# A change to a kernel

A Trainium2 kernel in raw Bass. Each change is traced through the code before it is run; then its result is given, and at the end why.

## The inputs

From the reference program:

~~~python
kernel_name = 'mk_perceiver_d1_seqx_r8_eab2a7'
~~~

The reference program's inputs, by name, type and shape:

~~~text
x: float32 [1, 128, 512]
ctx_4096: float32 [1, 2048, 512]
L0_attn_w_qkv: float32 [6144, 512]
L0_attn_w_dense: float32 [512, 4096]
L0_ffn_W_gate: float16 [1792, 512]
L0_ffn_W_up: float16 [1792, 512]
L0_ffn_W_down: float16 [512, 1792]
~~~

## The kernel

This version passes the check below. Parts that the changes do not touch are left out, as marked.

~~~python
from contextlib import ExitStack
import concourse.bass as bass
from concourse import mybir
ALU = mybir.AluOpType
ACT = mybir.ActivationFunctionType
AX_X = mybir.AxisListType.X
F32 = mybir.dt.float32
F32R = mybir.dt.float32r
F16 = mybir.dt.float16
BF16 = mybir.dt.bfloat16
P = 128
TB = 4
RAW_SLOTS = 5
EARLY_SLOTS = 3
WT_SLOTS = 12
TP_BANKS = 3
WHOLE_SLOTS, TURN_SLOTS = 4, 8
TURN_LEAD, HIGH_LEAD, LOW_LEAD, DVE_LOW_LEAD, LATE_LEAD = 10, 8, 7, 7, 6
REFILL = 12
PREPARED = 12
ATT_SLOTS = 4
PLAIN, LATE_DENSE = 1, 3
LEAD = 3
WARM_UP, WARM_NORM, WARM_LAST = 7, 6, 9
CTX_SLOTS, SPLIT_ROWS = 6, 8
EPS = 1e-5
MASKED, LARGE = -1e30, 3e38
def plan_blocks(n_ctx, n_kv, n_q):
    fillers = [(kind, i) for i in range(n_kv) for kind in "kv"] + [("dense", i) for i in range(n_q)]
    blocks = [("ctx", i) for i in range(n_ctx)]
    for g in range(n_q):
        blocks += [fillers[g], ("q", g)]
    return blocks + fillers[n_q:]
def perceiver_layer_kernel(nc: bass.Bass, x, ctx_in, w_qkv, w_dense, w_gate, w_up, w_down, out):
    _, S, D = x.shape
    SK = ctx_in.shape[1]
    HD = w_dense.shape[1]
    M = w_gate.shape[0]
    DH = 128
    KVD = (w_qkv.shape[0] - HD) // 2
    KVH = KVD // DH
    G = HD // KVD
    BW = TB * P
    assert S == P and D == BW and G == TB and SK % BW == 0 and M % (2 * P) == 0
    SCALE = float(DH) ** -0.5
    NCTX, NKV, NQ = SK // BW, KVD // BW, HD // BW
    BLOCKS = plan_blocks(NCTX, NKV, NQ)
    NB = len(BLOCKS)
    EARLY_BLOCKS = RAW_SLOTS + EARLY_SLOTS
    NU = NB * TB
    NC = NCTX * TB
    last_unit = {k: b * TB + TB - 1 for b, k in enumerate(BLOCKS)}
    def whole_units(b):
        if BLOCKS[b][0] in ("ctx", "dense"):
            return 0
        return PLAIN
    whole = [u % TB < whole_units(u // TB) for u in range(NU)]
    dve_low = [BLOCKS[u // TB][0] == "dense" and
               (u % TB == TB - 1 or u % TB == TB - 2 and u // TB >= NB - LATE_DENSE and u // TB != NB - 2)
               for u in range(NU)]
    n_dve_low = [sum(dve_low[:u]) for u in range(NU)]
    is_ctx = [u < NC for u in range(NU)]
    n_turned = [u - NC for u in range(NU)]
    n_split = [sum(not w for w in whole[:u]) for u in range(NU)]
    n_low = [n - NC for n in n_split]
    n_pool_low = [n - d for n, d in zip(n_low, n_dve_low)]
    n_whole = [sum(whole[:u]) for u in range(NU)]
    whole_list = [u for u in range(NU) if whole[u]]
    split_units = [u for u in range(NU) if not whole[u]]
    NC_IN, NC_DN = D // P, M // P
    NF = -(-M // BW)
    with ExitStack() as ctx:
        def sb(name, shape, dt=F32):
            return ctx.enter_context(nc.sbuf_tensor(name, shape, dt))
        def sem(name):
            return ctx.enter_context(nc.semaphore(name))
        raw = sb("raw", [P, RAW_SLOTS, TB, BW])
        wt_hi = sb("wt_hi", [P, WT_SLOTS, BW], F32R)
        wt_lo = sb("wt_lo", [P, WT_SLOTS, BW], F32R)
        turned_whole = sb("turned_whole", [P, WHOLE_SLOTS, BW])
        turned_split = sb("turned_split", [P, TURN_SLOTS, BW])
        ffn_wt = sb("ffn_wt", [P, 3, NC_IN * M], F16)
        x_sb = sb("x_sb", [P, D])
        x1_sb = sb("x1_sb", [P, D])
        xn_sb = sb("xn_sb", [P, D])
        xT_hi = sb("xT_hi", [P, TB, P], F32R)
        xT_lo = sb("xT_lo", [P, TB, P], F32R)
        xT_full = sb("xT_full", [P, PLAIN, P])
        kT = sb("kT", [P, KVH, P])
        v_sb = sb("v_sb", [P, KVH, P])
        qk_sb = sb("qk_sb", [P, BW])
        qT = sb("qT", [P, G * P])
        p_sb = sb("p_sb", [P, G, P])
        pT = sb("pT", [P, G * P])
        o_sb = sb("o_sb", [P, G * P])
        aT_hi = sb("aT_hi", [P, ATT_SLOTS, TB, P], F32R)
        aT_lo = sb("aT_lo", [P, ATT_SLOTS, TB, P], F32R)
        warm = sb("warm", [P, BW], BF16)
        ident = sb("ident", [P, P])
        mask = sb("mask", [P, P])
        stats = sb("stats", [P, 3, 2, 6])
        x1_stats = sb("x1_stats", [P, 4, 6])
        row_sum = sb("row_sum", [P, 2])
        neg_mean = sb("neg_mean", [P, 2])
        x1_sum = sb("x1_sum", [P, 3])
        mv = sb("mv", [P, 3, 2])
        rstd = sb("rstd", [P, 3])
        var_eps = sb("var_eps", [P, 2])
        minus_half = sb("minus_half", [P, 1])
        x_max = sb("x_max", [P, NCTX])
        x_runmax = sb("x_runmax", [P, 2])
        x_negmax = sb("x_negmax", [P, 2])
        x_shrink = sb("x_shrink", [P, 1])
        x_sum = sb("x_sum", [P, NCTX])
        x_tot = sb("x_tot", [P, 2])
        x_scale = sb("x_scale", [P, 2])
        s_negmax = sb("s_negmax", [P, NQ, G])
        s_sum = sb("s_sum", [P, NQ, G])
        s_inv = sb("s_inv", [P, NQ, G])
        flat = ffn_wt[:].rearrange("p a b -> p (a b)").bitcast(F32)
        xp_sb = flat[:, 0:SK].rearrange("p (b n) -> p b n", b=NCTX)
        xpT_sb = flat[:, SK:2 * SK].rearrange("p (b n) -> p b n", b=NCTX)
        early = flat[:, 2 * SK:2 * SK + EARLY_SLOTS * TB * BW].rearrange("p (s t n) -> p s t n", s=EARLY_SLOTS, t=TB)
        def wt_slot(n):
            return n % CTX_SLOTS if n < NC else (n - NC) % WT_SLOTS
        spare = [t[:].rearrange("p a h t -> p (a h t)") for t in (aT_hi, aT_lo)]
        row_hi, row_lo = ([w[:, n, :] for n in range(CTX_SLOTS, WT_SLOTS)] + [t[:, n * BW:(n + 1) * BW] for n in range(2)]
                          for w, t in zip((wt_hi, wt_lo), spare))
        p_hi, p_lo = ([t[:, n * BW:(n + 1) * BW] for n in (2, 3)] for t in spare)
        assert len(row_hi) == SPLIT_ROWS and ATT_SLOTS * TB * P >= 4 * BW
        def split_tiles(b):
            return max(0, min(TB, SPLIT_ROWS - TB * b))
        def raw_slot(b):
            if b < EARLY_BLOCKS:
                return b, (raw[:, b] if b < RAW_SLOTS else early[:, b - RAW_SLOTS]), None
            s = (b - EARLY_BLOCKS) % RAW_SLOTS
            return s, raw[:, s], (b - EARLY_BLOCKS if b < EARLY_BLOCKS + RAW_SLOTS else b - RAW_SLOTS)
        def raw_count(b):
            before = raw_slot(b)[2]
            parts = 4 if b >= NCTX else 0 if b == 0 else 1
            return 16 * parts + (0 if before is None else raw_count(before))
        area = raw[:].rearrange("p s t n -> p (s t n)")
        last_slot = raw_slot(NB - 1)[0]
        tail_at = [n for k in range(RAW_SLOTS) if k != last_slot for n in range(k * TB, k * TB + TB)]
        def tail(n):
            return area[:, tail_at[n] * D:(tail_at[n] + 1) * D]
        x2_sb, out_sb = tail(0), tail(1)
        x3T_hi, x3T_lo = (tail(n)[:, 0:D // 2].bitcast(F16).rearrange("p (c t) -> p c t", c=TB) for n in (2, 3))
        silu_sb = [tail(4 + f) for f in range(NF)]
        h_sb = [tail(8 + f) for f in range(NF)]
        NH = NF - 1
        assert NC_DN + 2 * NH <= 2 * WT_SLOTS and 2 * NH <= WT_SLOTS
        down_w = [wt_hi[:, k] if k < WT_SLOTS else wt_lo[:, 2 * NH + k - WT_SLOTS] for k in range(NC_DN)]
        hT_hi, hT_lo = ([wt_lo[:, n0 + f] for f in range(NH)] + [xT[:].rearrange("p c t -> p (c t)")]
                        for n0, xT in ((0, xT_hi), (NH, xT_lo)))
        gate_w = ffn_wt[:, 0].rearrange("p (c m) -> p c m", c=NC_IN)
        up_w = ffn_wt[:, 1].rearrange("p (c m) -> p c m", c=NC_IN)
        down_f16 = ffn_wt[:, 2].rearrange("p (k n) -> p k n", k=NC_DN)
        bank = [ctx.enter_context(nc.psum_tensor(f"bank{i}", [P, BW], F32)) for i in range(8)]
        tp = bank[0:TP_BANKS]
        tp_of = [bank[5] if u == TB - 1 else tp[u % TP_BANKS] for u in range(NC)]
        x_scores = bank[3:3 + NCTX]
        x_early, x_late = bank[7], bank[3:6]
        norm_bank = [[bank[7], bank[6]], [bank[1], bank[6]], [bank[5], bank[6]]]
        LATE_PARTS = [slice(0, D // 2), slice(D // 2, 3 * D // 4), slice(3 * D // 4, D)]
        proj = bank[0:2]
        qkT_out, pT_out, scores, att_out, aT_out, dense = bank[2:8]
        dense_last = bank[0]
        raw_landed = [sem(f"raw_landed{i}") for i in range(EARLY_BLOCKS)]
# ... lines 170 to 186 left out
        norm_ready = sem("norm_ready")
        normT_ready = sem("normT_ready")
        normT_full_ready = sem("normT_full_ready")
        normT_hi_ready = sem("normT_hi_ready")
        normT_lo_ready = sem("normT_lo_ready")
        x_negmax_ready = sem("x_negmax_ready")
        x_exp_ready = sem("x_exp_ready")
# ... lines 194 to 225 left out
        def quadrant_src(kind, i, q):
            if kind == "dense":
                rows, q0 = w_dense, i * BW
            else:
                rows = {"q": w_qkv[0:HD], "k": w_qkv[HD:HD + KVD], "v": w_qkv[HD + KVD:]}[kind][i * BW:(i + 1) * BW]
                q0 = 0
            return rows[:, q0 + q * P:q0 + (q + 1) * P].rearrange("(j b) d -> b j d", b=32)
        def wait_unit_ready(eng, u):
            if is_ctx[u]:
                eng.wait_ge(lo_ready, u + 1)
            elif whole[u]:
                eng.wait_ge(unit_turned, n_turned[u] + 1)
            else:
                wait_low(eng, u)
        def wait_low(eng, u):
            if dve_low[u]:
                eng.wait_ge(dve_lo_ready, n_dve_low[u] + 1)
            else:
                eng.wait_ge(turned_lo_ready, n_pool_low[u] + 1)
        def turned(u):
            if whole[u]:
                return turned_whole[:, n_whole[u] % WHOLE_SLOTS, :]
            return turned_split[:, n_low[u] % TURN_SLOTS, :]
        def wait_turned_free(eng, u):
            if whole[u] and n_whole[u] >= WHOLE_SLOTS:
                eng.wait_ge(unit_used, whole_list[n_whole[u] - WHOLE_SLOTS] + 1)
            elif not whole[u] and n_low[u] >= TURN_SLOTS:
                wait_low(eng, split_units[n_split[u] - TURN_SLOTS])
        def wait_block_turned(eng, b):
            eng.wait_ge(unit_turned, n_turned[TB * b + TB - 1] + 1)
        PROJ = [k for k in BLOCKS if k[0] in "kvq"]
        QK = [k for k in PROJ if k[0] != "v"]
        COPY, XPOSE, SCORE, EXP, PROBS, VALUES, OUT = range(7)
        when = {}
        for k in PROJ:
            when[k, COPY], when[k, XPOSE] = last_unit[k] + 1, last_unit[k] + (2 if k == ("q", NQ - 1) else 3)
            if k[0] == "q":
                start = last_unit["dense", k[1]] - TB + 1
                when[k, SCORE] = when[k, XPOSE] + 2
                when[k, EXP] = when[k, SCORE] + 1
# ... lines 266 to 268 left out
        STEPS = range(NC, NU)
        def due(step, stage):
            return [k for k in PROJ if when.get((k, stage)) == step]
        def ahead(step, lead):
            return max(step + lead + 1, NC + PREPARED + (step - NC) * REFILL // 16)
        groups = [min(TB, NC_DN - TB * f) for f in range(NF)]
        gate_bank = [bank[i] for i in (0, 2, 4, 0)]
        up_bank = [bank[i] for i in (1, 3, 6, 1)]
        hT_bank = [bank[i] for i in (5, 2, 5, 2)]
        down_bank = [dense, bank[3]]
        block = ctx.enter_context(nc.Block())
        @block.sync
        def _(sp):
            for b, (kind, i) in enumerate(BLOCKS):
                slot, dst, old = raw_slot(b)
                if old is not None and old < NCTX:
                    sp.wait_ge(x_pv_done, old + 1 if old < NCTX - 1 else NCTX - 1 + len(LATE_PARTS))
                elif old is not None:
                    wait_block_turned(sp, old)
                if kind == "ctx":
                    src = ctx_in[0][i * BW:(i + 1) * BW].rearrange("(t p) n -> p t n", p=P)
                    if b == 0:
                        for t in range(TB):
                            sp.dma_start(dst[:, t, :], src[:, t, :]).then_inc(ctx0_landed[t], 16)
                    else:
                        sp.dma_start(dst, src).then_inc(raw_landed[slot], 16)
                    continue
                for q in (0, 2, 1, 3):
                    part = dst[32 * q:32 * q + 32].rearrange("p t n -> p (t n)").rearrange("p (j d) -> p j d", d=P)
                    sp.dma_start(part, quadrant_src(kind, i, q)).then_inc(raw_landed[slot], 16)
            sp.wait_ge(x_pv_done, NCTX - 1 + len(LATE_PARTS))
            wait_block_turned(sp, EARLY_BLOCKS - 1)
            sp.dma_start_transpose(gate_w, w_gate).then_inc(gate_landed, 16)
            sp.dma_start_transpose(up_w, w_up).then_inc(up_landed, 16)
            sp.dma_start_transpose(down_f16, w_down).then_inc(down_landed, 16)
            for n in range(2):
                s = slice(n * D // 2, (n + 1) * D // 2)
                sp.wait_ge(result_ready, n + 1)
                sp.dma_start(out[0][:, s], out_sb[:, s]).then_inc(out_stored, 16)
            sp.wait_ge(out_stored, 32)
        CONSTS = 5
        @block.gpsimd
        def _(pool):
            def inverse_root(k, var):
                pool.wait_ge(var_ready, k + 1)
                nc.gpsimd.tensor_tensor(rstd[:, k:k + 1], var, minus_half[:],
                                        ALU.pow).then_inc(rstd_ready, 1)
            nc.gpsimd.memset(minus_half[:], -0.5).then_inc(consts_ready, 1)
            nc.gpsimd.memset(ident[:], 0.0).then_inc(consts_ready, 1)
            nc.gpsimd.memset(mask[:], 0.0).then_inc(consts_ready, 1)
            pool.wait_ge(consts_ready, 3)
            nc.gpsimd.affine_select(out=ident[:], in_=ident[:], compare_op=ALU.not_equal, fill=1.0, base=0,
                                    pattern=[[-1, P]], channel_multiplier=1).then_inc(consts_ready, 1)
            nc.gpsimd.affine_select(out=mask[:], in_=mask[:], compare_op=ALU.is_ge, fill=MASKED, base=0,
                                    pattern=[[-1, P]], channel_multiplier=1).then_inc(consts_ready, 1)
            done = [NC]
            def lows_to(n):
                for u in range(done[0], min(n, NU)):
                    if not whole[u] and not dve_low[u]:
                        pool.wait_ge(turned_hi_ready, n_low[u] + 1)
                        nc.gpsimd.tensor_tensor(wt_lo[:, wt_slot(n_split[u]), :],
                                                turned(u),
                                                wt_hi[:, wt_slot(n_split[u]), :].bitcast(F32),
                                                ALU.subtract).then_inc(turned_lo_ready, 1)
                done[0] = max(done[0], min(n, NU))
            def split_row(r):
                b, t = divmod(r, TB)
                if b == 0:
                    pool.wait_ge(ctx0_landed[t], 16)
                else:
                    pool.wait_ge(raw_landed[b], raw_count(b))
                nc.gpsimd.tensor_copy(row_hi[r], raw[:, b, t, :]).then_inc(row_hi_ready, 1)
                pool.wait_ge(row_hi_ready, r + 1)
                nc.gpsimd.tensor_tensor(row_lo[r], raw[:, b, t, :], row_hi[r].bitcast(F32),
                                        ALU.subtract).then_inc(row_lo_ready, 1)
            pool.wait_ge(norm_ready, 2)
            for r in range(TB):
                split_row(r)
            inverse_root(0, var_eps[:, 0:1])
            for r in range(TB, SPLIT_ROWS):
                split_row(r)
            lows_to(NC + PREPARED - 2)
            inverse_root(1, var_eps[:, 1:2])
            for step in STEPS:
                lows_to(ahead(step, LOW_LEAD))
            inverse_root(2, mv[:, 2, 1:2])
        @block.tensor
        def _(pe):
            done = [0]
            def transposes_to(n):
                for u in range(done[0], min(n, NC)):
                    b, c = divmod(u, TB)
                    if c == 0:
                        pe.wait_ge(raw_landed[b], raw_count(b))
                    if u >= TP_BANKS:
                        pe.wait_ge(lo_ready, u - TP_BANKS + 1)
                    for t in range(TB):
                        last = nc.tensor.transpose(tp_of[u][:, t * P:(t + 1) * P],
                                                   raw[:, b, t, c * P:(c + 1) * P], ident[:])
                    last.then_inc(unit_transposed, 1)
                done[0] = max(done[0], min(n, NC))
            def warm_up(n, out):
                for _ in range(n):
                    nc.tensor.matmul(out[:], warm[:, 0:P], warm[:], start=True, stop=True)
            def transpose_row_tile(t):
                pe.wait_ge(ctx0_landed[t], 16)
                for c in range(TB):
                    n = (c % 2 * 2 + t % 2) * P
                    mm = nc.tensor.transpose(tp_of[t // 2 * 2 + c // 2][:, n:n + P], raw[:, 0, t, c * P:(c + 1) * P],
                                             ident[:])
                    if t % 2 and c % 2:
                        mm.then_inc(unit_transposed, 1)
            def first_block_piece(u):
                dst = x_scores[0][:, u // 2 * 2 * P:(u // 2 * 2 + 2) * P]
                pair = u % 2
                pe.wait_ge(normT_hi_ready, pair + 1)
                for ready, w in ((hi_ready, wt_hi), (lo_ready, wt_lo)):
                    pe.wait_ge(ready, u + 1)
                    for c in range(2):
                        nc.tensor.matmul(dst, xT_hi[:, 2 * pair + c, :], w[:, u, 2 * c * P:(2 * c + 2) * P],
                                         start=(u == 0 and c == 0 and w is wt_hi), stop=False)
            def first_block_low():
                for u in range(TB):
                    dst = x_scores[0][:, u // 2 * 2 * P:(u // 2 * 2 + 2) * P]
                    pair = u % 2
                    pe.wait_ge(normT_lo_ready, pair + 1)
                    for c in range(2):
                        mm = nc.tensor.matmul(dst, xT_lo[:, 2 * pair + c, :], wt_hi[:, u, 2 * c * P:(2 * c + 2) * P],
                                              start=False, stop=(u == TB - 1 and c == 1))
                    mm.then_inc(unit_used, 1)
            def transpose4(dst, tile_of, signal):
                for t in range(TB):
                    last = nc.tensor.transpose(dst[:, t * P:(t + 1) * P], tile_of(t), ident[:])
                last.then_inc(signal, 1)
            def transpose_norm(k):
                for n in range(2):
                    pe.wait_ge(norm_ready, 2 * k + n + 1)
                    for t in range(2):
                        last = nc.tensor.transpose(norm_bank[k][n][:, t * P:(t + 1) * P],
                                                   xn_sb[:, (2 * n + t) * P:(2 * n + t + 1) * P], ident[:])
                    last.then_inc(normT_ready, 1)
            def projection_left(n):
                kind, i = PROJ[n]
                if kind == "v":
                    pe.wait_ge(v_ready, i + 1)
                else:
                    pe.wait_ge(qk_copied, QK.index(PROJ[n]) + 1)
            def product(u):
                b, c = divmod(u, TB)
                kind, i = BLOCKS[b]
                if b == NB - 1:
                    if c == 0:
                        last_block(i % ATT_SLOTS)
                    return
                first, final = c == 0, c == TB - 1
                full, hi, lo, dst = None, xT_hi[:, c, :], xT_lo[:, c, :], None
                if kind == "ctx":
                    dst = x_scores[i]
                elif kind == "dense":
                    a, dst = i % ATT_SLOTS, dense
                    hi, lo = aT_hi[:, a, c, :], aT_lo[:, a, c, :]
                    first, final = first and i == 0, final and i == NQ - 1
                    if c == 0:
                        pe.wait_ge(aT_ready, i + 1)
                else:
                    n = PROJ.index((kind, i))
                    dst = proj[n % 2]
                    if whole[u]:
                        full = xT_full[:, c, :]
                    if c == 0 and n >= 2:
                        projection_left(n - 2)
                wait_unit_ready(pe, u)
                if whole[u]:
                    if b == NCTX and c == 0:
                        pe.wait_ge(normT_full_ready, 1)
                    nc.tensor.matmul(dst[:], full, turned(u),
                                     start=first, stop=False).then_inc(unit_used, 1)
                elif b == NCTX:
                    pe.wait_ge(normT_hi_ready, 2 + c // 2 + 1)
                    w_hi, w_lo = (w[:, wt_slot(n_split[u]), :] for w in (wt_hi, wt_lo))
                    nc.tensor.matmul(dst[:], hi, w_hi, start=first, stop=False)
                    nc.tensor.matmul(dst[:], hi, w_lo, start=False, stop=False)
                    if final:
                        for t in range(whole_units(b), TB):
                            pe.wait_ge(normT_lo_ready, 2 + t // 2 + 1)
                            w_hi = wt_hi[:, wt_slot(n_split[u - c + t]), :]
                            nc.tensor.matmul(dst[:], xT_lo[:, t, :], w_hi, start=False,
                                             stop=(t == TB - 1)).then_inc(unit_used, 1)
                else:
                    w_hi, w_lo = (w[:, wt_slot(n_split[u]), :] for w in (wt_hi, wt_lo))
                    nc.tensor.matmul(dst[:], hi, w_hi, start=first, stop=False)
                    nc.tensor.matmul(dst[:], hi, w_lo, start=False, stop=False)
                    nc.tensor.matmul(dst[:], lo, w_hi, start=False, stop=final).then_inc(unit_used, 1)
            def last_block(a):
                units = [TB * (NB - 1) + t for t in range(TB)]
                def operands(t, s):
                    at = wt_slot(n_split[units[t]])
                    return aT_hi[:, a, t, :], aT_lo[:, a, t, :], wt_hi[:, at, s], wt_lo[:, at, s]
                for n, dst in enumerate((dense, dense_last)):
                    s = slice(n * BW // 2, (n + 1) * BW // 2)
                    if n == 0:
                        pe.wait_ge(aT_hi_ready, NQ)
                    for t in range(TB):
                        if n == 0:
                            wait_unit_ready(pe, units[t])
                        hi, _, w_hi, w_lo = operands(t, s)
                        nc.tensor.matmul(dst[:, s], hi, w_hi, start=(n == 1 and t == 0), stop=False)
                        nc.tensor.matmul(dst[:, s], hi, w_lo, start=False, stop=False)
                    if n == 0:
                        pe.wait_ge(aT_ready, NQ)
                    for t in range(TB):
                        _, lo, w_hi, _ = operands(t, s)
                        mm = nc.tensor.matmul(dst[:, s], lo, w_hi, start=False, stop=(t == TB - 1))
                        if n == 1:
                            mm.then_inc(unit_used, 1)
                    if n == 0:
                        mm.then_inc(dense_half, 1)
            def transpose_x_probs(b):
                pe.wait_ge(x_exp_ready, b + 1)
                transpose4(x_scores[b], lambda t: xp_sb[:, b, t * P:(t + 1) * P], x_pT_ready)
            def early_values(b):
                pe.wait_ge(x_pT_copied, b + 1)
                n = split_tiles(b)
                for t in range(n):
                    pe.wait_ge(row_lo_ready, TB * b + t + 1)
                    for half in (row_hi, row_lo):
                        nc.tensor.matmul(x_early[:], p_hi[b][:, t * P:(t + 1) * P], half[TB * b + t],
                                         start=(b == 0 and t == 0 and half is row_hi), stop=False)
                for t in range(n, TB):
                    mm = nc.tensor.matmul(x_early[:], xpT_sb[:, b, t * P:(t + 1) * P], raw[:, b, t, :],
                                          start=False, stop=(b == NCTX - 2 and t == TB - 1))
                if n:
                    pe.wait_ge(x_pT_lo_ready, b + 1)
                for t in range(n):
                    mm = nc.tensor.matmul(x_early[:], p_lo[b][:, t * P:(t + 1) * P], row_hi[TB * b + t],
                                          start=False, stop=False)
                mm.then_inc(x_pv_done, 1)
            def late_values(b):
                pe.wait_ge(x_pT_copied, b + 1)
                for n, s in enumerate(LATE_PARTS):
                    for t in range(TB):
                        mm = nc.tensor.matmul(x_late[n][:, s], xpT_sb[:, b, t * P:(t + 1) * P], raw[:, b, t, s],
                                              start=(t == 0), stop=(t == TB - 1))
                    mm.then_inc(x_pv_done, 1)
            pe.wait_ge(warm_ready, 1)
            warm_up(WARM_UP, bank[4])
            pe.wait_ge(consts_ready, CONSTS)
            for t in range(2):
                transpose_row_tile(t)
# ... lines 518 to 525 left out
            for u in range(TB, NC):
                transposes_to(u + LEAD + 1 if u > TB else u + LEAD)
                product(u)
                if u >= NC - 2:
# ... lines 530 to 539 left out
            def transpose_qk(j):
                pe.wait_ge(qk_copied, j + 1)
                if j >= 1:
                    pe.wait_ge(qkT_ready, j)
                transpose4(qkT_out, lambda t: qk_sb[:, t * P:(t + 1) * P], qk_transposed)
            def score(g):
                pe.wait_ge(qkT_ready, QK.index(("q", g)) + 1)
                if g >= 1:
                    pe.wait_ge(negmax_ready, G * g)
                for h in range(G):
                    s = slice(h * P, (h + 1) * P)
                    mm = nc.tensor.matmul(scores[:, s], qT[:, s], kT[:, g, :], start=True, stop=True)
                mm.then_inc(scored, 1)
            def transpose_probs(g):
                pe.wait_ge(exp_ready, G * (g + 1))
                if g >= 1:
                    pe.wait_ge(pT_ready, g)
                transpose4(pT_out, lambda t: p_sb[:, t, :], p_transposed)
            def values(g):
                pe.wait_ge(pT_ready, g + 1)
                if g % TB == 0:
                    pe.wait_ge(v_ready, g // TB + 1)
                if g >= 1:
                    pe.wait_ge(o_ready, g)
                for h in range(G):
                    s = slice(h * P, (h + 1) * P)
                    mm = nc.tensor.matmul(att_out[:, s], pT[:, s], v_sb[:, g, :], start=True, stop=True)
                mm.then_inc(att_ready, 1)
            def transpose_out(g):
                pe.wait_ge(o_ready, g + 1)
                if g >= 1:
                    pe.wait_ge(aT_ready, g)
                transpose4(aT_out, lambda t: o_sb[:, t * P:(t + 1) * P], o_transposed)
# ... lines 573 to 589 left out
            def gate_up(f):
# ... lines 591 to 595 left out
                for w, dst, signal in ((gate_w, gate_bank[f], gate_ready), (up_w, up_bank[f], up_ready)):
                    if f == 0 and w is up_w:
                        pe.wait_ge(up_landed, 16)
                    for part in (x3T_hi, x3T_lo):
                        for c in range(TB):
                            if f == 0 and w is gate_w:
                                pe.wait_ge(normT_hi_ready if part is x3T_hi else normT_lo_ready, 4 + c // 2 + 1)
                            mm = nc.tensor.matmul(dst[:, 0:n], part[:, c, :], w[:, c, BW * f:BW * f + n],
                                                  start=(part is x3T_hi and c == 0),
                                                  stop=(part is x3T_lo and c == TB - 1))
                    mm.then_inc(signal, 1)
            def transpose_h(f):
                pe.wait_ge(h_ready, f + 1)
                if f >= 2:
                    pe.wait_ge(hT_lo_ready, f - 1)
                for t in range(groups[f]):
                    last = nc.tensor.transpose(hT_bank[f][:, t * P:(t + 1) * P], h_sb[f][:, t * P:(t + 1) * P], ident[:])
                last.then_inc(hT_ready, 1)
            def down(f):
                pe.wait_ge(hT_lo_ready, f + 1)
                last = f == NF - 1
                tiles = range(groups[f])
                for n, t in [(n, t) for n in range(2) for t in tiles] if last else [(n, t) for t in tiles for n in range(2)]:
                    k = 4 * f + t
                    s = slice(n * D // 2, (n + 1) * D // 2)
                    pe.wait_ge(down_w_ready, k + 1)
                    nc.tensor.matmul(down_bank[n][:, s], hT_hi[f][:, t * P:(t + 1) * P], down_w[k][:, s],
                                     start=(k == 0), stop=False)
                    mm = nc.tensor.matmul(down_bank[n][:, s], hT_lo[f][:, t * P:(t + 1) * P], down_w[k][:, s],
                                          start=False, stop=(k == NC_DN - 1))
                    if last and t == groups[f] - 1:
                        mm.then_inc(down_done, 1)
            for f in range(NF + 2):
                if f < NF:
                    gate_up(f)
                if 1 <= f <= NF:
                    transpose_h(f - 1)
                if f >= 2:
                    down(f - 2)
        @block.scalar
        def _(act):
            act.dma_start(x_sb[:], x[0]).then_inc(x_landed, 16)
            done, turned_done = [0], [NC]
            def highs_to(n):
                for u in range(done[0], min(n, NC)):
                    act.wait_ge(unit_transposed, u + 1)
                    if u >= CTX_SLOTS:
                        act.wait_ge(unit_used, u - CTX_SLOTS + 1)
                    nc.scalar.activation(wt_hi[:, wt_slot(u), :], tp_of[u][:], ACT.Copy).then_inc(hi_ready, 1)
                done[0] = max(done[0], min(n, NC))
            def turned_highs_to(n):
                for u in range(turned_done[0], min(n, NU)):
                    if not whole[u]:
                        act.wait_ge(unit_turned, n_turned[u] + 1)
                        if n_low[u] >= WT_SLOTS:
                            act.wait_ge(unit_used, split_units[n_split[u] - WT_SLOTS] + 1)
                        elif n_low[u] >= CTX_SLOTS:
                            act.wait_ge(x_pv_done, NCTX - 2)
                        else:
                            act.wait_ge(unit_used, NC)
                        nc.scalar.activation(wt_hi[:, wt_slot(n_split[u]), :], turned(u),
                                             ACT.Copy).then_inc(turned_hi_ready, 1)
                turned_done[0] = max(turned_done[0], min(n, NU))
            def norm_high(k, n, dst):
                act.wait_ge(normT_ready, 2 * k + n + 1)
                nc.scalar.activation(dst[:, 2 * n:2 * n + 2, :].rearrange("p c t -> p (c t)"),
                                     norm_bank[k][n][:, 0:2 * P], ACT.Copy).then_inc(normT_hi_ready, 1)
            highs_to(1)
            for n in range(2):
                norm_high(0, n, xT_hi)
            highs_to(2)
            for u in range(NC):
                highs_to(u + LEAD + 1)
            def x_exp(b, m):
                nc.scalar.activation(xp_sb[:, b, :], x_scores[b][:], ACT.Exp, bias=x_negmax[:, m:m + 1],
                                     scale=rstd[:, 0:1], accum_out=x_sum[:, b:b + 1]).then_inc(x_exp_ready, 1)
            def x_probs(b):
                act.wait_ge(x_pT_ready, b + 1)
                n = P * split_tiles(b)
                if n:
                    copied = nc.scalar.activation(p_hi[b][:, 0:n], x_scores[b][:, 0:n], ACT.Copy)
                if n < BW:
                    copied = nc.scalar.activation(xpT_sb[:, b, n:], x_scores[b][:, n:], ACT.Copy)
                copied.then_inc(x_pT_copied, 1)
            act.wait_ge(x_negmax_ready, 1)
            for b in range(NCTX - 1):
                x_exp(b, 0)
            for b in range(NCTX - 1):
                x_probs(b)
            act.wait_ge(x_negmax_ready, 2)
            x_exp(NCTX - 1, 1)
            nc.scalar.activation(x_shrink[:], x_runmax[:, 0:1], ACT.Exp, scale=rstd[:, 0:1],
                                 bias=x_negmax[:, 1:2]).then_inc(x_shrink_ready, 1)
            turned_highs_to(NC + 2 * TB)
            x_probs(NCTX - 1)
            turned_highs_to(NC + PREPARED)
            act.wait_ge(normT_ready, 3)
            nc.scalar.activation(xT_full[:].rearrange("p c t -> p (c t)"), norm_bank[1][0][:, 0:PLAIN * P],
                                 ACT.Copy).then_inc(normT_full_ready, 1)
            for n in range(2):
                norm_high(1, n, xT_hi)
            for step in STEPS:
                for kind, i in due(step, COPY):
                    src = proj[PROJ.index((kind, i)) % 2]
                    act.wait_ge(rstd_ready, 2)
                    act.wait_ge(unit_used, last_unit[kind, i] + 1)
                    if kind == "v":
                        nc.scalar.activation(v_sb[:, TB * i:TB * i + TB, :].rearrange("p h e -> p (h e)"), src[:],
                                             ACT.Copy, scale=rstd[:, 1:2]).then_inc(v_ready, 1)
                    else:
                        j = QK.index((kind, i))
                        if j >= 1:
                            act.wait_ge(qk_transposed, j)
                        nc.scalar.activation(qk_sb[:], src[:], ACT.Copy, scale=rstd[:, 1:2]).then_inc(qk_copied, 1)
                for kind, i in due(step, XPOSE):
                    if kind == "v":
                        continue
                    act.wait_ge(qk_transposed, QK.index((kind, i)) + 1)
                    if kind == "k":
                        dst = kT[:, TB * i:TB * i + TB, :].rearrange("p h t -> p (h t)")
                    else:
                        dst = qT[:]
                        if i >= 1:
                            act.wait_ge(scored, i)
                    nc.scalar.activation(dst, qkT_out[:], ACT.Copy).then_inc(qkT_ready, 1)
                for kind, i in due(step, EXP):
                    for h in range(G):
                        act.wait_ge(negmax_ready, G * i + h + 1)
                        nc.scalar.activation(p_sb[:, h, :], p_sb[:, h, :], ACT.Exp,
                                             bias=s_negmax[:, i, h:h + 1], scale=-1.0,
                                             accum_out=s_sum[:, i, h:h + 1]).then_inc(exp_ready, 1)
                for kind, i in due(step, PROBS):
                    act.wait_ge(p_transposed, i + 1)
                    if i >= 1:
                        act.wait_ge(att_ready, i)
                    nc.scalar.activation(pT[:], pT_out[:], ACT.Copy).then_inc(pT_ready, 1)
                for kind, i in due(step, OUT):
                    act.wait_ge(o_transposed, i + 1)
                    if i >= ATT_SLOTS:
                        act.wait_ge(unit_used, last_unit["dense", i - ATT_SLOTS] + 1)
                    nc.scalar.activation(aT_hi[:, i % ATT_SLOTS].rearrange("p h t -> p (h t)"),
                                         aT_out[:], ACT.Copy).then_inc(aT_hi_ready, 1)
                turned_highs_to(ahead(step, HIGH_LEAD if step < last_unit["q", NQ - 1] - 1 else LATE_LEAD))
            for n in range(2):
                norm_high(2, n, x3T_hi)
            act.wait_ge(unit_used, NU)
            def down_weights(k0, k1):
                for k in range(k0, min(k1, NC_DN)):
                    nc.scalar.activation(down_w[k], down_f16[:, k, :], ACT.Copy).then_inc(down_w_ready, 1)
            for f in range(NF + 1):
                if f < NF:
                    n = P * groups[f]
                    act.wait_ge(gate_ready, f + 1)
                    nc.scalar.activation(silu_sb[f][:, 0:n], gate_bank[f][:, 0:n], ACT.Silu).then_inc(silu_ready, 1)
                if f == 0:
                    act.wait_ge(down_landed, 16)
                    down_weights(0, 7)
                if f >= 1:
                    n = P * groups[f - 1]
                    act.wait_ge(hT_ready, f)
                    nc.scalar.activation(hT_hi[f - 1][:, 0:n], hT_bank[f - 1][:, 0:n], ACT.Copy).then_inc(hT_hi_ready, 1)
                down_weights(7 + 3 * f, 10 + 3 * f)
        @block.vector
        def _(dve):
            chain = [0]
            def link(ins):
                chain[0] += 1
                ins.then_inc(dve_done, 1)
                dve.wait_ge(dve_done, chain[0])
            done, turns_done = [0], [NC]
            def turns_to(n):
                for u in range(turns_done[0], min(n, NU)):
                    b, c = divmod(u, TB)
                    slot, src, _ = raw_slot(b)
                    if c == 0:
                        dve.wait_ge(raw_landed[slot], raw_count(b))
                    wait_turned_free(dve, u)
                    part = src.rearrange("p t n -> p (t n)").rearrange("p (j d) -> p j d", d=P)[:, :, 32 * c:32 * c + 32]
                    nc.vector.transpose(turned(u).rearrange("p (j b) -> p j b", b=32),
                                        part).then_inc(unit_turned, 1)
                turns_done[0] = max(turns_done[0], min(n, NU))
            def lows_to(n):
                for u in range(done[0], min(n, NC)):
                    dve.wait_ge(hi_ready, u + 1)
                    nc.vector.tensor_tensor(wt_lo[:, wt_slot(u), :], tp_of[u][:],
                                            wt_hi[:, wt_slot(u), :].bitcast(F32),
                                            ALU.subtract).then_inc(lo_ready, 1)
                done[0] = max(done[0], min(n, NC))
            def turned_low(u):
                dve.wait_ge(turned_hi_ready, n_low[u] + 1)
                nc.vector.tensor_tensor(wt_lo[:, wt_slot(n_split[u]), :], turned(u),
                                        wt_hi[:, wt_slot(n_split[u]), :].bitcast(F32),
                                        ALU.subtract).then_inc(dve_lo_ready, 1)
            def half_stats(k, n, src):
                nc.vector.bn_stats(stats[:, k, n, :], src[:, n * D // 2:(n + 1) * D // 2]).then_inc(dve_done, 1)
                chain[0] += 1
            def norm(k, src):
                dve.wait_ge(dve_done, chain[0])
                nc.vector.bn_aggr(mv[:, k, :], stats[:, k, :, :]).then_inc(var_ready, 1)
                dve.wait_ge(rstd_ready, k + 1)
                for n in range(2):
                    s = slice(n * D // 2, (n + 1) * D // 2)
                    nc.vector.tensor_scalar(xn_sb[:, s], src[:, s], mv[:, k, 0:1], rstd[:, k:k + 1], ALU.subtract,
                                            ALU.mult).then_inc(norm_ready, 1)
            def norm_low(k, n, dst, hi):
                dve.wait_ge(normT_hi_ready, 2 * k + n + 1)
                h = slice(2 * n, 2 * n + 2)
                nc.vector.tensor_tensor(dst[:, h, :].rearrange("p c t -> p (c t)"), norm_bank[k][n][:, 0:2 * P],
                                        hi[:, h, :].rearrange("p c t -> p (c t)"),
                                        ALU.subtract).then_inc(normT_lo_ready, 1)
            def x_probs_low(b):
                dve.wait_ge(x_pT_copied, b + 1)
                n = P * split_tiles(b)
                nc.vector.tensor_tensor(p_lo[b][:, 0:n], x_scores[b][:, 0:n], p_hi[b][:, 0:n].bitcast(F32),
                                        ALU.subtract).then_inc(x_pT_lo_ready, 1)
# ... lines 811 to 814 left out
            for n in range(2):
                s = slice(n * D // 2, (n + 1) * D // 2)
                nc.vector.tensor_scalar(xn_sb[:, s], x_sb[:, s], neg_mean[:, 0:1], None,
                                        ALU.add).then_inc(norm_ready, 1)
            lows_to(1)
            for n in range(2):
                norm_low(0, n, xT_lo, xT_hi[:].bitcast(F32))
            lows_to(TB)
            for n in range(2):
                half_stats(0, n, x_sb)
# ... lines 825 to 827 left out
            for u in range(NC):
                if u != NC - TB - 1:
                    lows_to(u + LEAD + 1)
                if u % TB == TB - 1:
                    b = u // TB
# ... lines 833 to 841 left out
                    if m == 0:
                        link(nc.vector.tensor_reduce(x_runmax[:, 0:1], x_max[:, 0:NCTX - 1], AX_X, ALU.max))
                    else:
                        link(nc.vector.tensor_tensor(x_runmax[:, 1:2], x_runmax[:, 0:1], x_max[:, b:b + 1], ALU.max))
                    dve.wait_ge(rstd_ready, 1)
# ... lines 847 to 850 left out
            x_probs_low(1)
            turns_to(NC + PREPARED - TB)
            dve.wait_ge(x_exp_ready, NCTX)
            link(nc.vector.tensor_reduce(x_tot[:, 0:1], x_sum[:, 0:NCTX - 1], AX_X, ALU.add))
# ... lines 855 to 858 left out
            link(nc.vector.tensor_scalar(x_scale[:, 0:1], x_scale[:, 1:2], x_shrink[:], None, ALU.mult))
            turns_to(NC + PREPARED)
            dve.wait_ge(x_pv_done, NCTX - 1)
            link(nc.vector.scalar_tensor_tensor(out=x1_sb[:], in0=x_early[:], scalar=x_scale[:, 0:1],
                                                in1=x_sb[:], op0=ALU.mult, op1=ALU.add))
            def quarter_stats(k):
                nc.vector.bn_stats(x1_stats[:, k, :], x1_sb[:, k * D // 4:(k + 1) * D // 4]).then_inc(dve_done, 1)
                chain[0] += 1
# ... lines 867 to 886 left out
            for n in range(2):
                norm_low(1, n, xT_lo, xT_hi[:].bitcast(F32))
            for step in STEPS:
                turns_to(ahead(step, TURN_LEAD))
# ... lines 891 to 914 left out
                for lead, blocks in ((DVE_LOW_LEAD, range(NCTX, NB - LATE_DENSE)),
                                     (LATE_LEAD - 1, range(NB - LATE_DENSE, NB))):
                    u = step + lead
                    if u // TB in blocks and dve_low[u]:
                        turned_low(u)
            s = slice(D // 2, D)
            dve.wait_ge(dense_half, 1)
            link(nc.vector.tensor_tensor(x2_sb, dense[:], x1_sb[:], ALU.add))
            half_stats(2, 0, x2_sb)
            dve.wait_ge(dve_done, chain[0])
# ... lines 925 to 947 left out
_INS = ["x", "ctx_4096", "L0_attn_w_qkv", "L0_attn_w_dense", "L0_ffn_W_gate", "L0_ffn_W_up", "L0_ffn_W_down"]
def kernel(**inputs):
# ... lines 950 to 954 left out
    for name in _INS:
        a = np.ascontiguousarray(inputs[name])
        arrays[f"in_{name}"] = a
        args.append(nc.dram_tensor(f"in_{name}", a.shape, mybir.dt.from_np(a.dtype), kind="ExternalInput").ap())
    out = nc.dram_tensor("out", inputs["x"].shape, F32, kind="ExternalOutput").ap()
    perceiver_layer_kernel(nc, *args, out)
    r = run_bass_kernel_spmd(nc, [arrays], core_ids=[0])
    return r.results[0]["out"]
~~~

## The check

Each version is built for the chip and then run in the instruction-level simulator with its race detector on. The run must end, and the outputs must be finite and agree with the reference within bounds. A version can fail by a data race, a semaphore race, a deadlock, NaN or inf, wrong values, a read of memory that it has not written, or a refusal by the build. The simulator fills memory that was never written with NaN and refuses most reads of bytes that still belong to an earlier tile.

## Change 1, to the kernel above

~~~diff
--- before.py
+++ after.py
@@ -14,7 +14,7 @@
 EARLY_SLOTS = 3
 WT_SLOTS = 12
 TP_BANKS = 3
-WHOLE_SLOTS, TURN_SLOTS = 4, 8
+WHOLE_SLOTS, TURN_SLOTS = 3, 9
 TURN_LEAD, HIGH_LEAD, LOW_LEAD, DVE_LOW_LEAD, LATE_LEAD = 10, 8, 7, 7, 6
 REFILL = 12
 PREPARED = 12
@@ -51,11 +51,9 @@
     NC = NCTX * TB
     last_unit = {k: b * TB + TB - 1 for b, k in enumerate(BLOCKS)}
     def whole_units(b):
-        if BLOCKS[b][0] in ("ctx", "dense"):
-            return 0
-        return PLAIN
+        return PLAIN if BLOCKS[b][0] == "q" else 0
     whole = [u % TB < whole_units(u // TB) for u in range(NU)]
-    dve_low = [BLOCKS[u // TB][0] == "dense" and
+    dve_low = [u // TB > NCTX and BLOCKS[u // TB][0] != "q" and
                (u % TB == TB - 1 or u % TB == TB - 2 and u // TB >= NB - LATE_DENSE and u // TB != NB - 2)
                for u in range(NU)]
     n_dve_low = [sum(dve_low[:u]) for u in range(NU)]
@@ -347,7 +345,7 @@
             inverse_root(0, var_eps[:, 0:1])
             for r in range(TB, SPLIT_ROWS):
                 split_row(r)
-            lows_to(NC + PREPARED - 2)
+            lows_to(NC + 2 * TB)
             inverse_root(1, var_eps[:, 1:2])
             for step in STEPS:
                 lows_to(ahead(step, LOW_LEAD))
@@ -439,7 +437,7 @@
                         projection_left(n - 2)
                 wait_unit_ready(pe, u)
                 if whole[u]:
-                    if b == NCTX and c == 0:
+                    if b == NCTX + 1:
                         pe.wait_ge(normT_full_ready, 1)
                     nc.tensor.matmul(dst[:], full, turned(u),
                                      start=first, stop=False).then_inc(unit_used, 1)
@@ -686,14 +684,13 @@
             x_exp(NCTX - 1, 1)
             nc.scalar.activation(x_shrink[:], x_runmax[:, 0:1], ACT.Exp, scale=rstd[:, 0:1],
                                  bias=x_negmax[:, 1:2]).then_inc(x_shrink_ready, 1)
-            turned_highs_to(NC + 2 * TB)
+            turned_highs_to(NC + 2 * TB - 1)
             x_probs(NCTX - 1)
             turned_highs_to(NC + PREPARED)
-            act.wait_ge(normT_ready, 3)
+            for n in range(2):
+                norm_high(1, n, xT_hi)
             nc.scalar.activation(xT_full[:].rearrange("p c t -> p (c t)"), norm_bank[1][0][:, 0:PLAIN * P],
                                  ACT.Copy).then_inc(normT_full_ready, 1)
-            for n in range(2):
-                norm_high(1, n, xT_hi)
             for step in STEPS:
                 for kind, i in due(step, COPY):
                     src = proj[PROJ.index((kind, i)) % 2]
~~~

### Trace

1. The hunks, in order.
 - Constants: `WHOLE_SLOTS, TURN_SLOTS = 3, 9` resizes `turned_whole` and `turned_split`.
 - `whole_units` now returns `PLAIN` for "q" blocks only. `dve_low` now also covers k and v blocks beyond `NCTX`. This moves `n_split`, `n_low`, `n_dve_low`, `n_pool_low`, `n_whole` and the slots of `wt_hi`/`wt_lo`.
 - Pool: the first `lows_to` stops at `NC + 2 * TB`.
 - PE: the `normT_full_ready` wait moves to block `NCTX + 1`.
 - ACT: the first `turned_highs_to` stops one unit earlier. `act.wait_ge(normT_ready, 3)` goes, and the `xT_full` copy from `norm_bank[1][0]` moves behind both `norm_high(1, n, xT_hi)`.

2. Sizes. `x_scores = bank[3:3 + NCTX]` with `x_early` in bank 7 and two split blocks fits `NCTX` = 4, so `NC` = 16. The last q must run its stages before the last dense block, which fits `NKV` = 2 and `NQ` = 8; these are inferred values. Then the blocks are k0 = 4, q0 = 5, v0 = 6, q1 = 7, k1 = 8, q2 = 9, v1 = 10, q3 = 11, d0 = 12, and so on to d7 = 23, with `NU` = 96. The slot sum stays 12 x 2 KiB, so space is unchanged.

3. Unit lists. Whole units are 20, 28, 36, 44, 52, 60, 68, 76. Split units start 16-19 (`n_low` 0-3), 21-23 (4-6), 24-27 (7-10), 29 (11), 30 (12). `dve_low` holds 27, 35, 43, 51, 59, 67, 75, 83, 86, 87, 91, 94, 95. Does the DVE loop visit each? `u = step + lead` starts at 23, so 27 comes at step 20, 35 at 28, 43 at 36 and 83 at 76. With lead 5, 86 comes at 81 and 95 at 90. Unit 19 would be missed, but `u // TB > NCTX` leaves it to Pool. The order rises, so `dve_lo_ready` counts agree with `n_dve_low`.

4. Are the weight slots safe at the start? Units 16-19, 21, 22 take slots 0-5 behind `act.wait_ge(unit_used, NC)`. Unit 23 has `n_low` 6, slot 6, which holds `row_hi[0]`; it waits `x_pv_done` >= 2, after both split blocks' values. That explains the new bound `NC + 2 * TB - 1`: unit 23 now follows `x_probs(NCTX - 1)`. `early_values(1)` needs `x_pT_lo_ready` 2 and `row_lo_ready` 8, both produced before the turned lows on DVE and Pool. For these units Pool writes `wt_lo` only after `turned_hi_ready`, so it inherits those waits.

5. Can the prepared phase deadlock? DVE's turns up to `turns_to(NC + PREPARED - TB)` make 16-23, seven split units in nine slots, with no wait. `turns_to(28)` makes 24-27; 26 (`n_low` 9) waits for low 16 and 27 waits for low 17, that is `turned_lo_ready` 1 and 2. Pool's `lows_to(24)` gives these once ACT has done highs 16 and 17 in `turned_highs_to(23)`, which precedes `x_probs(3)`. Pool's unit 23 waits for its high in ACT's second call, behind `x_probs(NCTX - 1)`; for unit 23 that call itself waits for unit 23 turned and `x_pv_done` 2. `inverse_root(1, ...)` then follows. No cycle in the printed lines.

6. Steady phase. `turns_to(ahead(step, TURN_LEAD))` at step 20 reaches unit 30, which waits for split index 3, unit 19. Unit 38 (`n_low` 19) waits for index 10, unit 27, whose DVE low was issued at step 20, while 38 is turned at step 28. Late, the unit turned at step s is s + 10 and its ninth predecessor is s + 1, below the s + 4 already issued. ACT's unit 30 at step 20 waits `unit_used` 17.

7. Does block 4 still supply that count? At unit 19, `for t in range(whole_units(b), TB)` now runs t = 0..3 and signals four times, so 16-19 are counted together at unit 19, giving 20. ACT's step 20 already waits for 20 for k0's COPY, and PE unit 19 needs only lows 16-19 and `normT_lo_ready` 3 and 4, which come before ACT's steps. Unit 16 opens bank 0 with `start=first`, and the last t has `stop`. The count closes.

8. DVE low 35 at step 28 needs ACT's high 35, issued at step 27 (`ahead(27, 8)` = 36). Its slot waits for index 5, unit 22, so `unit_used` 23. The printed stages give ACT no wait on DVE step 28 at its step 27. Whole slots: unit 44 is the fourth, turned at step 34, and waits `unit_used` 21. All early enough.

9. `normT_full_ready`: block 5's only whole unit, 20, waits for it before writing `proj[1]` = bank 1. That bank is also `norm_bank[1][0]`. DVE's read of bank 1 is covered by `normT_lo_ready` 3, waited at unit 19. So PE does not overwrite bank 1 under either reader, and the removed `normT_ready` 3 wait is repeated inside `norm_high(1, 0, xT_hi)`.

10. Does moving the `xT_full` copy disturb the two readers of bank 1? ACT now runs: `norm_high(1, 0)` reading bank 1 and raising `normT_hi_ready` to 3; `norm_high(1, 1)` reading bank 6 after `normT_ready` 4; then `nc.scalar.activation(xT_full..., norm_bank[1][0][:, 0:PLAIN * P], ...)` reading bank 1 again. DVE runs `norm_low(1, 0)`: `dve.wait_ge(normT_hi_ready, 3)`, then a `tensor_tensor` reading `norm_bank[1][0][:, 0:2 * P]`, bank 1.

11. Is anything between these last two? ACT has no wait on `normT_lo_ready`, and DVE's wait for 3 is met before the `xT_full` copy. Before the change both ACT reads of bank 1 preceded the increment to 3, so DVE's read followed them. Now they are unordered on all 128 partitions. Both only read, so the bytes cannot change. The Trainium skill's page on PSUM nevertheless states that ScalarE and VectorE on one bank and quadrant at once collide, reads against reads included, with wrong data for the readers.

12. Can they overlap in time? By the vector page's table, DVE takes about (120 + 256) / 0.96 = 392 ns, and ACT's bank 6 copy about (172 + 256) / 1.2 = 357 ns. If `normT_ready` 4 is already up, the `xT_full` read starts near the end of DVE's read, so overlap is plausible. The elementwise operands themselves stay legal.

13. Weighing. Slots, counts and the deadlock checks close. The one new unordered pair is ACT's `xT_full` read against DVE's `norm_low(1, 0)` read on bank 1. If two reads of one PSUM bank count as a conflict, the version fails there; if only pairs with a write count, it passes. The forecast leans narrowly to the bank conflict.

Verdict before the run: it fails with a data race (chance of passing: 47 in 100).

### Result

The version failed with a data race.

~~~text
PsumBankConflict: PSUM bank conflict (core 0): DVE READ(bank1) and the earlier Activation READ(bank1) both use PSUM bank 1, partitions 0-31, and nothing orders them: the earlier instruction is Activation instruction #42 and engine DVE is only synchronized with Activation instructions through #40.
Prior Instruction I-1503 : ACT Activation out=[dt.float32@xT_full_set:[[128, 128], [1, 128]]] in=[dt.float32@bank1_set:[[512, 128], [1, 128]], 0, 1, 0] func=ActivationFunctionType.Copy  update:S[normT_full_ready]++1
Current Instruction I-2030 : DVE TensorTensor wait:S[normT_hi_ready]>=3 out=[dt.float32r@xT_lo_set:[[512, 128], [1, 256]]] in=[dt.float32@bank1_set:[[512, 128], [1, 256]], dt.float32@xT_hi_set:[[512, 128], [1, 256]]] op=AluOpType.subtract  update:S[normT_lo_ready]++1
~~~

## Trying a fix

Steps 10 to 12 found it. Activation #42 is the `xT_full` copy; #40 is `norm_high(1, 0, xT_hi)`, which raises `normT_hi_ready` to 3 for DVE's read. The moved copy must wait for that read, signalled by `normT_lo_ready` 3; the new order can stay.

~~~diff
--- before.py
+++ after.py
@@ -690,4 +690,5 @@
             for n in range(2):
                 norm_high(1, n, xT_hi)
+            act.wait_ge(normT_lo_ready, 3)
             nc.scalar.activation(xT_full[:].rearrange("p c t -> p (c t)"), norm_bank[1][0][:, 0:PLAIN * P],
                                  ACT.Copy).then_inc(normT_full_ready, 1)
~~~

`norm_low` raises `normT_lo_ready` twice for each norm, so 3 is the completion of `norm_low(1, 0)`, DVE's read of bank 1. Its own wait, `normT_hi_ready` 3, is met before ACT reaches the new wait, so no cycle forms. Unit 20 still waits for `normT_full_ready` before overwriting the bank. The remaining risk is a second fault in the moved slots and counts or in left-out lines; steps 3 to 8 make that less likely. Chance of passing: 86 in 100.

The patched version passed the check.

The run confirms that the wait at `normT_lo_ready` 3 orders the two reads of bank 1 and that no second fault follows; the patched version was not run on a chip. The patch cures the fault with a real order and keeps the new place of the copy. The copy, and ACT's instructions behind it, now wait for DVE's `norm_low(1, 0)`. No hunk of the change was tested alone.

## Why change 1 failed

The Trainium skill's PSUM page gives the rule that decides: ScalarE and VectorE on one bank and quadrant need an order, reads against reads included. Before the change the `xT_full` copy stood before both `norm_high` calls, so the wait of `norm_low(1, 0)` covered it.

A chip is exposed too: that page measured `PSUM_COLLISION` and wrong reader data for such reads. Whether these two overlap in time there was not run.

The trace in hindsight. Steps 10 and 11 decided it: the pair, the bank, the semaphore value 3 and the read-against-read rule.

A false step. Step 7: "PE unit 19 needs only lows 16-19 and `normT_lo_ready` 3 and 4"; unit 19 also waits for `normT_hi_ready` 2 + 3 // 2 + 1 = 4. ACT raises that before its steps, so the conclusion stands. Step 5's "with no wait" holds for the slots only: units 16 and 20 still wait for `raw_landed`, whose DMAs SP issues for blocks 4 and 5 without a wait.

Step 13's open doubt, whether two reads count as a conflict, is settled for the checker. Step 12's overlap in time on a chip is not settled. Step 2's `NCTX`, `NKV` and `NQ` were inferred, not printed; the bank 1 finding does not depend on `NKV` or `NQ`. The patched version's pass bears out that the slots and counts close.

To carry over. When a PSUM access is moved past the increment that releases another engine's access to the same bank and quadrant, check that some wait still orders the two, even if both only read.
